# A change to a kernel

A Trainium2 kernel in raw Bass. Each change is traced through the code before it is run; then its result is given, and at the end why.

## The inputs

From the reference program:

~~~python
kernel_name = 'mk_sandwich_d1_jaxref_r4_c8a413'
~~~

The reference program's inputs, by name, type and shape:

~~~text
L0_attn_X: float32 [4, 1024, 256]
L0_attn_q1_w: float32 [256, 256]
L0_attn_k1_w: float32 [256, 256]
L0_attn_k2_w: float32 [256, 256]
L0_attn_gw_w: float32 [1, 16]
L0_attn_sw_w: float32 [1, 16]
L0_attn_c_proj_w: float32 [256, 256]
L0_ffn_wqkv: float32 [2, 256, 1536]
L0_ffn_q_scale: float32 [2, 64]
L0_ffn_k_scale: float32 [2, 64]
L0_ffn_wo: float32 [2, 512, 256]
L0_ffn_ln_g: float32 [2, 256]
L0_ffn_ln_b: float32 [2, 256]
L0_ffn_w1: float32 [2, 256, 1364]
L0_ffn_b1: float32 [2, 1364]
L0_ffn_w2: float32 [2, 682, 256]
L0_ffn_b2: float32 [2, 256]
~~~

## The kernel

This version passes the check below. Parts that the changes do not touch are left out, as marked.

~~~python
from contextlib import ExitStack
import concourse.bass as bass
from concourse import mybir
F32 = mybir.dt.float32
ALU = mybir.AluOpType
ACT = mybir.ActivationFunctionType
AX = mybir.AxisListType
P = 128
D = 256
KD = D // P
BATCH, SEQ = 4, 1024
CHUNKS = SEQ // P
UNITS = 2
PAIRS = BATCH // UNITS
LH, LD = 16, 16
LPAD = 32
LT = LH * LPAD // P
LPT = LH // LT
DEPTH = 2
AH, AD = 8, 64
INNER = AH * AD
AT = INNER // P
HID = 682
HT = (HID + P - 1) // P
HLAST = HID - (HT - 1) * P
QK_SCALE = 8.0
SLOT_OF = (0, 2, 1, 3)
MASKED = -1e30
EPS = 1e-5
LAYER_PE = ["hT", "qk", "v", "qkT", "sa", "sb", "pa", "pb", "av", "oT", "wo", "xs", "h2T", "w1g", "w1a", "w2"]
LAYER_ACT = ["hT", "xph", "qk", "sq", "v", "qkT", "ea", "eb", "pa", "oT", "xph2", "h2T", "gelu"]
LAYER_DVE = ["ss", "ss_clip", "t2", "rot", "sc8", "ma", "nba", "mb", "nbb", "pb", "rden", "on", "x",
             "st_a", "st_b", "ln_agg", "ln_eps", "hn", "hid", "x2"]
LAYER_POOL = ["tab", "t1", "rnorm", "kn", "ln_rstd", "xb2"]
def layered(names):
    return [f"{n}{l}" for l in range(DEPTH) for n in names]
PE_STEPS = ["xT", "qT", "kT", "tok", "cum", "s1a", "s1b", "o1", "shift", "s2a", "s2b", "o2", "OT", "cproj"] \
    + layered(LAYER_PE)
ACT_STEPS = ["XT_halo", "XT", "QT", "QmT", "KT", "K2T", "K2tok", "egate", "lnG", "eL", "O1p", "OT"] \
    + layered(LAYER_ACT)
DVE_STEPS = ["ln0_stats", "ln0_agg", "ln0_eps", "X", "Qm", "K2T", "Ktok", "rdot", "rsum", "K2tok", "gsum", "e1", "sig",
             "G", "R", "Lmin", "Lclip", "Gc", "rGc", "u", "A1a", "A1b", "O1", "dS1", "S1", "En", "En0",
             "A2a", "A2b", "O", "dS2", "S2", "lnc_stats", "lnc_agg", "lnc_eps", "lnc", "mid_x",
             "lnz_stats", "lnz_agg", "lnz_eps", "z"] + layered(LAYER_DVE) \
    + ["lnf_stats", "lnf_agg", "lnf_eps", "lnf", "out"]
POOL_STEPS = ["ln0_rstd", "gdot", "Vu", "acc", "lnc_rstd", "lnz_rstd"] + layered(LAYER_POOL) + ["lnf_rstd"]
LAYER_STAGES = ["h", "qk", "v", "rot", "qkT", "sa", "sb", "pa", "pb", "av", "oT", "wo", "xs", "h2T",
                "w1g", "w1a", "w2"]
STAGES = [(s, None) for s in ("load", "ln0", "xT", "qT", "kT", "tok", "cum", "s1a", "s1b", "o1", "shift",
                              "s2a", "s2b", "o2", "OT", "cproj")] \
    + [(s, l) for l in range(DEPTH) for s in LAYER_STAGES] + [("out", None)]
ORDER = [(s, l, u) for s, l in STAGES for u in range(UNITS)]
class Done:
    def __init__(self, sems, steps):
        assert len(set(steps)) == len(steps)
        self.sems, self.steps, self.at = sems, steps, {n: i + 1 for i, n in enumerate(steps)}
    def value(self, step, chunk):
        return chunk * len(self.steps) + self.at[step]
def build(nc, x, xpos, q1T, k1T, k2T, gw, sw, cT, wqkv, qs, ks, wo, lg, lb, w1, b1, w2, b2, out):
    with ExitStack() as ctx:
        def sb(name, *shape):
            return ctx.enter_context(nc.sbuf_tensor(name, [P, *shape], F32))
        def sem(name):
            return ctx.enter_context(nc.semaphore(name))
        ident, shift, last, tri, ones = (sb(n, P) for n in ("ident", "shift", "last", "tri", "ones"))
        band = sb("band", 2 * P)
        heads = sb("heads", LPT * LD)
# ... lines 68 to 72 left out
        cw = sb("cw", KD, D)
        wqkv_s = [sb(f"wqkv{l}", KD, 3 * INNER) for l in range(DEPTH)]
        wo_s = [sb(f"wo{l}", AT, D) for l in range(DEPTH)]
        w1_s = [sb(f"w1_{l}", KD, 2 * HID) for l in range(DEPTH)]
        w2_s = [sb(f"w2_{l}", HT, D) for l in range(DEPTH)]
        scales = [sb(f"scales{l}", 4, AD) for l in range(DEPTH)]
        lgc, lbc = ([sb(f"{n}{l}", KD) for l in range(DEPTH)] for n in ("lgc", "lbc"))
        b1a, b1g = ([sb(f"{n}{l}", HT) for l in range(DEPTH)] for n in ("b1a", "b1g"))
        b2b = [sb(f"b2b{l}", D) for l in range(DEPTH)]
        def per_unit(name, *shape):
            return [sb(f"{name}{u}", *shape) for u in range(UNITS)]
        xin, x1, X = per_unit("xin", D), per_unit("x1", D), per_unit("X", D)
        tab, tabl = per_unit("tab", 4, AD), per_unit("tabl", 4, AD)
        XT = per_unit("XT", KD, P + 1)
        big, mid = per_unit("big", 2048), per_unit("mid", 4 * (P + 1) * 2 + 2 * LT * P)
# ... lines 88 to 90 left out
        acc = per_unit("acc", LH)
        vcur, hT, hn, scr, scr2, xo = (per_unit(n, w) for n, w in (
            ("vcur", INNER), ("hT", D), ("hn", D), ("scr", D), ("scr2", D), ("xo", D)))
        prevK = [[sb(f"prevK{l}_{u}", AT, P) for u in range(UNITS)] for l in range(DEPTH)]
        prevV = [[sb(f"prevV{l}_{u}", INNER) for u in range(UNITS)] for l in range(DEPTH)]
        xph = [[sb(f"xph{l}_{u}", P) for u in range(UNITS)] for l in range(DEPTH)]
        xph2 = [[sb(f"xph2{l}_{u}", P) for u in range(UNITS)] for l in range(DEPTH)]
        st6 = per_unit("st6", 2, 6)
        mv = per_unit("mv", 2)
# ... lines 100 to 104 left out
        logG, lc, gc, rgc, uu = (per_unit(n, LH) for n in ("logG", "lc", "gc", "rgc", "uu"))
        ssq, rnorm = per_unit("ssq", 2 * AH), per_unit("rnorm", 2 * AH)
        sc8, mx, nb, den, rden = (per_unit(n, AH) for n in ("sc8", "mx", "nb", "den", "rden"))
        QT = [m[:, 0:516].rearrange("p (t n) -> p t n", t=LT) for m in mid]
        QmT = [m[:, 516:1032].rearrange("p (t n) -> p t n", t=LT) for m in mid]
        KT = [m[:, 1032:1544].rearrange("p (t n) -> p t n", t=LT) for m in mid]
        K2T = [m[:, 1544:2056].rearrange("p (t n) -> p t n", t=LT) for m in mid]
        qkraw = [m[:, 0:1024] for m in mid]
        qkrot = [m[:, 1024:2048] for m in mid]
        qkT = [m[:, 0:1024].rearrange("p (s t n) -> p s t n", s=2, t=AT) for m in mid]
        on = [m[:, 1024:1536] for m in mid]
        oT = [m[:, 1536:2048].rearrange("p (t n) -> p t n", t=AT) for m in mid]
        slA = [ctx.enter_context(nc.psum_tensor(f"slA{u}", [P, 1024], F32)) for u in range(UNITS)]
        slB = [ctx.enter_context(nc.psum_tensor(f"slB{u}", [P, 1024], F32)) for u in range(UNITS)]
        pe_done = Done([sem(f"pe_done{u}") for u in range(UNITS)], PE_STEPS)
        act_done = Done([sem(f"act_done{u}") for u in range(UNITS)], ACT_STEPS)
        dve_done = Done([sem(f"dve_done{u}") for u in range(UNITS)], DVE_STEPS)
        pool_done = Done([sem(f"pool_done{u}") for u in range(UNITS)], POOL_STEPS)
        x_in = [sem(f"x_in{u}") for u in range(UNITS)]
        kv_kept = [[sem(f"kv_kept{l}_{u}") for u in range(UNITS)] for l in range(DEPTH)]
        stored = [sem(f"stored{u}") for u in range(UNITS)]
        w_first, w_rest, stage_in, padded, made, made2 = (sem(n) for n in (
            "w_first", "w_rest", "stage_in", "padded", "made", "made2"))
        class Prog:
            def __init__(self, eng, done):
                self.eng, self.done, self.n = eng, done, [0] * UNITS
            def start(self, chunk, first):
                self.chunk, self.first, self.n = chunk, first, [0] * UNITS
            def wait(self, done, u, step):
                self.eng.wait_ge(done.sems[u], done.value(step, self.chunk))
            def wait_before(self, done, u, step):
                if not self.first:
                    self.eng.wait_ge(done.sems[u], done.value(step, self.chunk) - len(done.steps))
            def inc(self, u, step):
                assert self.done.steps[self.n[u]] == step, (self.done.steps[self.n[u]], step)
                self.n[u] += 1
                return self.done.sems[u], 1
        def walk(eng, prog, stage):
            with eng.Fori(0, PAIRS) as pair:
                for u in range(UNITS):
                    eng.wait_ge(stored[u], pair * CHUNKS * 16)
                prog.start(pair * CHUNKS, True)
                prog.pair, prog.c = pair, 0
                for s, l, u in ORDER:
                    stage(s, l, u)
                with eng.Fori(1, CHUNKS) as c:
                    prog.start(pair * CHUNKS + c, False)
                    prog.pair, prog.c = pair, c
                    for s, l, u in ORDER:
                        stage(s, l, u)
        block = ctx.enter_context(nc.Block())
        @block.sync
        def _(sp):
            def load(dst, src, s):
                sp.dma_start(dst, src).then_inc(s, 16)
            for i, w in enumerate((q1T, k1T, k2T)):
                load(big[0][:, 512 * i:512 * i + 512].rearrange("p (k n) -> p k n", k=KD),
                     w.rearrange("(k p) n -> p k n", p=P), stage_in)
            load(gwb[:, :], gw.partition_broadcast(P), w_first)
            load(swb[:, :], sw.partition_broadcast(P), w_first)
            load(cw[:, :, :], cT.rearrange("(k p) n -> p k n", p=P), w_first)
            for l in range(DEPTH):
                load(wqkv_s[l][:, :, :], wqkv[l].rearrange("(k p) n -> p k n", p=P), w_rest)
                load(wo_s[l][:, :, :], wo[l].rearrange("(k p) n -> p k n", p=P), w_rest)
                load(w1_s[l][:, :, :], w1[l].rearrange("(k p) n -> p k n", p=P), w_rest)
                load(w2_s[l][:, 0:HT - 1, :], w2[l, 0:(HT - 1) * P].rearrange("(k p) n -> p k n", p=P), w_rest)
                load(w2_s[l][0:HLAST, HT - 1, :], w2[l, (HT - 1) * P:HID], w_rest)
                for i, s in ((0, qs), (2, ks)):
                    row = s[l].rearrange("(a n) -> a n", a=1)
                    half = AD // 2
                    load(scales[l][:, i, :], row.partition_broadcast(P), w_rest)
                    load(scales[l][:, i + 1, 0:half], row[:, half:AD].partition_broadcast(P), w_rest)
                    load(scales[l][:, i + 1, half:AD], row[:, 0:half].partition_broadcast(P), w_rest)
                load(b2b[l][:, :], b2[l].rearrange("(a n) -> a n", a=1).partition_broadcast(P), w_rest)
                with nc.allow_non_contiguous_dma("bias columns, once"):
                    load(lgc[l][:, :], lg[l].rearrange("(k p) -> p k", p=P), w_rest)
                    load(lbc[l][:, :], lb[l].rearrange("(k p) -> p k", p=P), w_rest)
                    for dst, o in ((b1a, 0), (b1g, HID)):
                        load(dst[l][:, 0:HT - 1], b1[l, o:o + (HT - 1) * P].rearrange("(k p) -> p k", p=P), w_rest)
                        load(dst[l][0:HLAST, HT - 1:HT],
                             b1[l, o + (HT - 1) * P:o + HID].rearrange("(p k) -> p k", k=1), w_rest)
            prog = Prog(sp, None)
            def stage(s, l, u):
                if s == "load":
                    prog.wait_before(dve_done, u, "mid_x")
                    prog.wait_before(pool_done, u, f"tab{DEPTH - 1}")
                    row = (prog.pair * UNITS + u) * SEQ + prog.c * P
                    sp.dma_start(xin[u][:, :], x[bass.ds(row, P), :]).then_inc(x_in[u], 16)
                    sp.dma_start(tab[u][:, :, :].rearrange("p a n -> p (a n)"),
                                 xpos[bass.ds(prog.c * P, P), :]).then_inc(x_in[u], 16)
                if s == "oT":
                    prog.wait(pe_done, u, f"av{l}")
                    sp.dma_start(prevK[l][u][:, :, :], qkT[u][:, 1, :, :]).then_inc(kv_kept[l][u], 16)
                    sp.dma_start(prevV[l][u][:, :], vcur[u][:, :]).then_inc(kv_kept[l][u], 16)
            walk(sp, prog, stage)
            for u in range(UNITS):
                sp.wait_ge(stored[u], PAIRS * CHUNKS * 16)
                for l in range(DEPTH):
                    sp.wait_ge(kv_kept[l][u], PAIRS * CHUNKS * 32)
        @block.gpsimd
        def _(pool):
            g = nc.gpsimd
            for t, v in ((ident, 0.0), (shift, 0.0), (last, 0.0), (tri, 1.0), (ones, 1.0), (band, 0.0),
                         (row0, 1.0), (zero, 0.0), (mhalf, -0.5), (heads, 1.0)):
                g.memset(t[:, :], v).then_inc(made, 1)
            for t in (*Ktok, *K2tok, q1w, k1w, k2w):
                g.memset(t[:], 0.0).then_inc(made, 1)
            pool.wait_ge(made, 10 + 2 * UNITS + 3)
            def sel(t, pattern, base, mult, op, fill):
                g.affine_select(out=t, in_=t, pattern=pattern, base=base, channel_multiplier=mult,
                                compare_op=op, fill=fill).then_inc(made2, 1)
            sel(ident[:, :], [[-1, P]], 0, 1, ALU.not_equal, 1.0)
            sel(shift[:, :], [[-1, P]], 1, 1, ALU.not_equal, 1.0)
            sel(last[:, :], [[-1, P]], -(P - 1), 1, ALU.not_equal, 1.0)
            sel(tri[:, :], [[1, P]], 0, -1, ALU.is_ge, 0.0)
# ... lines 220 to 223 left out
            sel(hv, [[-LPAD, LPT], [0, LD]], 0, 1, ALU.is_ge, 0.0)
            pool.wait_ge(made2, 8)
            sel(hv, [[LPAD, LPT], [0, LD]], LPAD - 1, -1, ALU.is_ge, 0.0)
            pool.wait_ge(w_first, 16 * 3)
            pool.wait_ge(w_rest, 16 * 2 * 18)
            prog = Prog(pool, pool_done)
            W, WB, I = prog.wait, prog.wait_before, prog.inc
            def rstd_of(u, name):
                W(dve_done, u, name + "_eps")
                g.tensor_tensor(rstd[u][:, :], ve[u][:, :], mhalf[:, 0:1], ALU.pow).then_inc(*I(u, name + "_rstd"))
            def stage(s, l, u):
                if s == "ln0":
                    rstd_of(u, "ln0")
                elif s == "tok":
                    W(dve_done, u, "X")
                    g.tensor_tensor(scr2[u][:, :].rearrange("p (h d) -> p h d", h=LH),
                                    X[u][:, :].rearrange("p (h d) -> p h d", h=LH),
                                    gwb[:, None, :].to_broadcast([P, LH, LD]), ALU.mult).then_inc(*I(u, "gdot"))
                elif s == "cum":
                    W(dve_done, u, "u")
                    g.tensor_tensor(Vu[u][:, :].rearrange("p (h d) -> p h d", h=LH),
                                    X[u][:, :].rearrange("p (h d) -> p h d", h=LH),
                                    uu[u][:, :, None].to_broadcast([P, LH, LD]), ALU.mult).then_inc(*I(u, "Vu"))
                    prev = zero[:, 0:LH] if prog.first else acc[u][:, :]
                    g.tensor_tensor(acc[u][:, :], prev, logG[u][:, :], ALU.add).then_inc(*I(u, "acc"))
                elif s == "cproj":
                    rstd_of(u, "lnc")
                    rstd_of(u, "lnz")
                elif s == "h":
                    pool.wait_ge(x_in[u], (prog.chunk + 1) * 32)
                    g.tensor_tensor(tabl[u][:, :, :], tab[u][:, :, :], scales[l][:, :, :],
                                    ALU.mult).then_inc(*I(u, f"tab{l}"))
                elif s == "rot":
                    W(pool_done, u, f"tab{l}")
                    W(act_done, u, f"qk{l}")
                    g.tensor_tensor(qkrot[u].rearrange("p (s h d) -> p s h d", s=2, h=AH),
                                    qkraw[u].rearrange("p (s h d) -> p s h d", s=2, h=AH),
                                    tabl[u][:, 0:4:2, None, :].to_broadcast([P, 2, AH, AD]),
                                    ALU.mult).then_inc(*I(u, f"t1{l}"))
                    W(dve_done, u, f"ss_clip{l}")
                    g.tensor_tensor(rnorm[u][:, :], ssq[u][:, :], mhalf[:, :], ALU.pow).then_inc(*I(u, f"rnorm{l}"))
                    W(pool_done, u, f"rnorm{l}")
                    W(dve_done, u, f"rot{l}")
                    k = qkrot[u][:, INNER:2 * INNER].rearrange("p (h d) -> p h d", h=AH)
                    g.tensor_tensor(k, k, rnorm[u][:, AH:2 * AH, None].to_broadcast([P, AH, AD]),
                                    ALU.mult).then_inc(*I(u, f"kn{l}"))
                elif s == "xs":
                    W(dve_done, u, f"ln_eps{l}")
                    g.tensor_tensor(rstd[u][:, :], ve[u][:, :], mhalf[:, 0:1], ALU.pow).then_inc(*I(u, f"ln_rstd{l}"))
                elif s == "w1g":
                    W(act_done, u, f"xph2{l}")
                    W(dve_done, u, f"hn{l}")
                    g.tensor_tensor(X[u][:, :], X[u][:, :], b2b[l][:, :], ALU.add).then_inc(*I(u, f"xb2{l}"))
                elif s == "out":
                    rstd_of(u, "lnf")
            walk(pool, prog, stage)
        @block.scalar
        def _(act):
            def A(out_, in_, func, **kw):
                return nc.scalar.activation(out_, in_, func, **kw)
            act.wait_ge(stage_in, 48)
            act.wait_ge(made, 10 + 2 * UNITS + 3)
            for i, w in enumerate((q1w, k1w, k2w)):
                A(w[:, :, :, 0:LD], big[0][:, 512 * i:512 * i + 512].rearrange("p (k h d) -> p k h d", k=KD, h=LH),
                  ACT.Copy).then_inc(padded, 1)
            act.wait_ge(padded, 3)
            act.wait_ge(made2, 9)
            act.wait_ge(w_rest, 16 * 2 * 18)
            prog = Prog(act, act_done)
            W, WB, I = prog.wait, prog.wait_before, prog.inc
            def stage(s, l, u):
                if s == "ln0":
                    WB(pe_done, u, "tok")
                    halo = zero[:, 0:KD, None] if prog.first else XT[u][:, :, P:P + 1]
                    A(XT[u][:, :, 0:1], halo, ACT.Copy).then_inc(*I(u, "XT_halo"))
                elif s == "xT":
                    W(pe_done, u, "xT")
                    W(act_done, u, "XT_halo")
                    A(XT[u][:, :, 1:P + 1], slA[u][:, 0:D].rearrange("p (k n) -> p k n", k=KD),
                      ACT.Copy).then_inc(*I(u, "XT"))
                elif s == "qT":
                    W(pe_done, u, "qT")
                    q = slB[u][:, :].rearrange("p (t n) -> p t n", t=LT)[:, :, 0:P + 1]
                    A(QT[u], q, ACT.Copy).then_inc(*I(u, "QT"))
                    A(QmT[u], q, ACT.Copy, scale=-1.0 / LD ** 0.5).then_inc(*I(u, "QmT"))
                elif s == "kT":
                    W(pe_done, u, "kT")
                    A(KT[u], slA[u][:, 0:512].rearrange("p (t n) -> p t n", t=LT), ACT.Copy).then_inc(*I(u, "KT"))
                    A(K2T[u], slA[u][:, 512:1024].rearrange("p (t n) -> p t n", t=LT), ACT.Tanh,
                      scale=0.01 / D ** 0.5).then_inc(*I(u, "K2T"))
                elif s == "tok":
                    W(pe_done, u, "tok")
                    A(K2tok[u][:, :, 0:LD], slB[u][:, 512:512 + D].rearrange("p (h d) -> p h d", h=LH), ACT.Tanh,
                      scale=0.01 / D ** 0.5).then_inc(*I(u, "K2tok"))
                    W(dve_done, u, "gsum")
                    A(ez[u][:, :], zz[u][:, :], ACT.Exp, scale=-1.0).then_inc(*I(u, "egate"))
                elif s == "cum":
                    W(dve_done, u, "G")
                    A(logG[u][:, :], gr[u][:, 0:LH], ACT.Ln).then_inc(*I(u, "lnG"))
                elif s == "s1a":
                    W(dve_done, u, "Lclip")
                    A(gc[u][:, :], lc[u][:, :], ACT.Exp).then_inc(*I(u, "eL"))
                elif s == "shift":
                    W(pe_done, u, "shift")
                    A(O1p[u][:, :], O1[u][:, :], ACT.Copy).then_inc(*I(u, "O1p"))
                elif s == "OT":
# ... lines 330 to 335 left out
                elif s == "qk":
                    W(pe_done, u, f"qk{l}")
                    if l:
                        act.wait_ge(kv_kept[l - 1][u], (prog.chunk + 1) * 32)
                    A(qkraw[u], slA[u][:, :], ACT.Copy).then_inc(*I(u, f"qk{l}"))
                    A(big[u][:, 0:1024], slA[u][:, :], ACT.Square).then_inc(*I(u, f"sq{l}"))
                elif s == "v":
                    W(pe_done, u, f"v{l}")
                    if l:
                        act.wait_ge(kv_kept[l - 1][u], (prog.chunk + 1) * 32)
                    elif not prog.first:
                        act.wait_ge(kv_kept[DEPTH - 1][u], prog.chunk * 32)
                    A(vcur[u][:, :], slB[u][:, 0:INNER], ACT.Copy).then_inc(*I(u, f"v{l}"))
                elif s == "qkT":
                    W(pe_done, u, f"qkT{l}")
                    A(qkT[u].rearrange("p s t n -> p (s t n)"), slA[u][:, :], ACT.Copy).then_inc(*I(u, f"qkT{l}"))
                elif s in ("pa", "pb") or s in ("sa", "sb"):
                    if s in ("sa", "sb"):
# ... lines 354 to 366 left out
                elif s == "oT":
                    W(pe_done, u, f"oT{l}")
                    A(oT[u].rearrange("p t n -> p (t n)"), slB[u][:, 0:INNER], ACT.Copy).then_inc(*I(u, f"oT{l}"))
                elif s == "xs":
                    W(pe_done, u, f"xs{l}")
# ... lines 372 to 385 left out
                elif s == "out":
                    W(dve_done, u, "out")
                    row = (prog.pair * UNITS + u) * SEQ + prog.c * P
                    act.dma_start(out[bass.ds(row, P), :], xo[u][:, :]).then_inc(stored[u], 16)
            walk(act, prog, stage)
        @block.tensor
        def _(pe):
# ... lines 393 to 398 left out
            W, WB, I = prog.wait, prog.wait_before, prog.inc
            def scores(u, slot, k_rows, q_rows, q0, groups):
                for t in range(LT):
                    for i, g in enumerate(groups):
                        r = g * LPAD
                        ins = mm(slot[u][:, (i * LT + t) * P:(i * LT + t + 1) * P], k_rows[u][r:r + LPAD, t, :],
                                 q_rows[u][r:r + LPAD, t, q0:q0 + P], start=True, stop=True)
                return ins
# ... lines 407 to 423 left out
            def stage(s, l, u):
                A, B = slA[u], slB[u]
                if s == "xT":
                    W(dve_done, u, "X")
                    WB(dve_done, u, f"hid{DEPTH - 1}")
                    for k in range(KD):
                        ins = tr(A[:, k * P:(k + 1) * P], X[u][:, k * P:(k + 1) * P], ident[:, :])
                    ins.then_inc(*I(u, "xT"))
                elif s == "qT":
                    W(act_done, u, "XT")
                    WB(dve_done, u, f"x2{DEPTH - 1}")
                    for t in range(LT):
                        for k in range(KD):
                            ins = mm(B[:, t * 256:t * 256 + P + 1],
                                     q1w[:, k, t * LPT:(t + 1) * LPT, :].rearrange("p h d -> p (h d)"),
                                     XT[u][:, k, :], start=k == 0, stop=k == KD - 1)
                    ins.then_inc(*I(u, "qT"))
                elif s == "kT":
                    for i, (w, c0) in enumerate(((k1w, 1), (k2w, 0))):
                        for t in range(LT):
                            for k in range(KD):
                                ins = mm(A[:, 512 * i + t * P:512 * i + (t + 1) * P],
                                         w[:, k, t * LPT:(t + 1) * LPT, :].rearrange("p h d -> p (h d)"),
                                         XT[u][:, k, c0:c0 + P], start=k == 0, stop=k == KD - 1)
                    ins.then_inc(*I(u, "kT"))
                elif s == "tok":
                    W(dve_done, u, "Qm")
                    for i, (w, c0) in enumerate(((k1w, 1), (k2w, 0))):
                        for k in range(KD):
                            ins = mm(B[:, 512 * i:512 * i + D], XT[u][:, k, c0:c0 + P], w[:, k, :, 0:LD],
                                     start=k == 0, stop=k == KD - 1)
                    ins.then_inc(*I(u, "tok"))
                elif s == "cum":
                    W(act_done, u, "lnG")
                    W(act_done, u, "K2T")
                    ins = mm(A[:, 0:LH], tri[:, :], logG[u][:, :], start=True, stop=prog.first)
                    if not prog.first:
                        WB(pool_done, u, "acc")
                        ins = mm(A[:, 0:LH], ones[:, :], acc[u][:, :], start=False, stop=True)
                    ins.then_inc(*I(u, "cum"))
                elif s == "s1a":
                    W(dve_done, u, "Lmin")
                    scores(u, slA, KT, QT, 1, (0, 1)).then_inc(*I(u, "s1a"))
                elif s == "s1b":
                    W(dve_done, u, "K2tok")
                    scores(u, slB, KT, QT, 1, (2, 3)).then_inc(*I(u, "s1b"))
                elif s == "o1":
                    W(dve_done, u, "A1b")
                    W(pool_done, u, "Vu")
                    read_out(u, slA, QT, 1, S1, Vu, Ktok).then_inc(*I(u, "o1"))
                elif s == "shift":
                    W(dve_done, u, "O1")
                    ins = mm(B[:, 0:D], shift[:, :], O1[u][:, :], start=True, stop=prog.first)
                    if not prog.first:
                        ins = mm(B[:, 0:D], last[:, :], O1p[u][:, :], start=False, stop=True)
                    ins.then_inc(*I(u, "shift"))
                elif s == "s2a":
                    W(dve_done, u, "dS1")
# ... lines 482 to 521 left out
                elif s == "qkT":
                    W(pool_done, u, f"kn{l}")
                    W(act_done, u, f"sq{l}")
                    for i in range(2 * AT):
                        ins = tr(A[:, i * P:(i + 1) * P], qkrot[u][:, i * P:(i + 1) * P], ident[:, :])
                    ins.then_inc(*I(u, f"qkT{l}"))
                elif s in ("sa", "sb"):
                    if s == "sa":
                        W(act_done, u, f"qkT{l}")
                        if not prog.first:
                            pe.wait_ge(kv_kept[l][u], prog.chunk * 32)
                    else:
                        W(act_done, u, f"v{l}")
# ... lines 535 to 556 left out
                elif s == "av":
                    W(act_done, u, f"pa{l}")
                    W(dve_done, u, f"pb{l}")
                    for h in range(AH):
# ... lines 561 to 564 left out
                        ins = mm(o, big[u][:, 256 * h + P:256 * h + 256], vcur[u][:, h * AD:(h + 1) * AD],
                                 start=prog.first, stop=True)
                    ins.then_inc(*I(u, f"av{l}"))
                elif s == "oT":
                    W(dve_done, u, f"on{l}")
                    for t in range(AT):
                        ins = tr(B[:, t * P:(t + 1) * P], on[u][:, t * P:(t + 1) * P], ident[:, :])
                    ins.then_inc(*I(u, f"oT{l}"))
                elif s == "wo":
                    W(act_done, u, f"oT{l}")
# ... lines 575 to 607 left out
        def _(dve):
            v = nc.vector
            dve.wait_ge(made2, 9)
            dve.wait_ge(padded, 3)
            dve.wait_ge(w_first, 16 * 3)
            dve.wait_ge(w_rest, 16 * 2 * 18)
            prog = Prog(dve, dve_done)
            W, WB, I = prog.wait, prog.wait_before, prog.inc
            def heads_of(t, n):
                return t.rearrange("p (h d) -> p h d", h=n)
            def settle(u):
                v.memset(carry[u][:, :], 0.0)
            def ln_stats(u, src, name):
                v.bn_stats(st6[u][:, 0, :], src).then_inc(*I(u, name + "_stats"))
                W(dve_done, u, name + "_stats")
                settle(u)
                v.bn_aggr(mv[u][:, :], st6[u][:, 0, :]).then_inc(*I(u, name + "_agg"))
                W(dve_done, u, name + "_agg")
                v.tensor_scalar(ve[u][:, :], mv[u][:, 1:2], EPS, None, ALU.add).then_inc(*I(u, name + "_eps"))
            def ln_apply(u, dst, src, name, step):
                W(dve_done, u, name + "_eps")
                W(pool_done, u, name + "_rstd")
                v.tensor_scalar(dst, src, mv[u][:, 0:1], rstd[u][:, 0:1], ALU.subtract,
                                ALU.mult).then_inc(*I(u, step))
            def masked(u, slot, half, step):
                v.tensor_tensor(big[u][:, 1024 * half:1024 * half + 1024].rearrange("p (h n) -> p h n", h=8),
                                slot[u][:, :].rearrange("p (h n) -> p h n", h=8),
                                tri[:, None, :].to_broadcast([P, 8, P]), ALU.mult).then_inc(*I(u, step))
            def grow_state(u, state, n):
                ds = slA[u][:, 512:768].rearrange("p (t n) -> p t n", t=LT)
                hm = heads[:, None, :].to_broadcast([P, LT, LPT * LD])
                tmp = scr[u][:, :].rearrange("p (t n) -> p t n", t=LT)
                v.tensor_tensor(tmp, ds, hm, ALU.mult).then_inc(*I(u, f"dS{n}"))
                W(dve_done, u, f"dS{n}")
                if prog.first:
                    v.tensor_copy(state[u][:, :, :], tmp).then_inc(*I(u, f"S{n}"))
                else:
                    v.tensor_tensor(state[u][:, :, :], state[u][:, :, :], tmp, ALU.add).then_inc(*I(u, f"S{n}"))
            def stage(s, l, u):
                A, B = slA[u], slB[u]
                if s == "ln0":
                    dve.wait_ge(x_in[u], (prog.chunk + 1) * 32)
                    WB(dve_done, u, "lnf")
                    WB(act_done, u, f"gelu{DEPTH - 1}")
                    ln_stats(u, xin[u][:, :], "ln0")
                    ln_apply(u, X[u][:, :], xin[u][:, :], "ln0", "X")
                elif s == "qT":
                    W(act_done, u, "QmT")
                    q = B[:, :].rearrange("p (t n) -> p t n", t=LT)[:, :, 0:P + 1]
                    v.scalar_tensor_tensor(QmT[u], q, -0.02 / LD ** 0.5, QmT[u], ALU.mult,
                                           ALU.max).then_inc(*I(u, "Qm"))
                elif s == "kT":
                    W(act_done, u, "K2T")
                    k2 = K2T[u]
                    v.tensor_scalar(k2, k2, 0.5, 0.5, ALU.mult, ALU.add).then_inc(*I(u, "K2T"))
                elif s == "tok":
                    W(pe_done, u, "tok")
                    k = heads_of(B[:, 0:D], LH)
                    v.tensor_copy(Ktok[u][:, :, 0:LD], k).then_inc(*I(u, "Ktok"))
                    v.tensor_tensor(heads_of(scr[u][:, :], LH), k, swb[:, None, :].to_broadcast([P, LH, LD]),
                                    ALU.mult).then_inc(*I(u, "rdot"))
                    W(dve_done, u, "rdot")
# ... lines 670 to 673 left out
                    v.tensor_scalar(k2, k2, 0.5, 0.5, ALU.mult, ALU.add).then_inc(*I(u, "K2tok"))
                    W(pool_done, u, "gdot")
                    v.tensor_reduce(zz[u][:, 0:LH], heads_of(scr2[u][:, :], LH), AX.X,
                                    ALU.add).then_inc(*I(u, "gsum"))
                    W(act_done, u, "egate")
                    v.tensor_scalar(ez[u][:, :], ez[u][:, :], 1.0, None, ALU.add).then_inc(*I(u, "e1"))
                    W(dve_done, u, "e1")
                    v.reciprocal(sig[u][:, :], ez[u][:, :]).then_inc(*I(u, "sig"))
                    W(dve_done, u, "sig")
                    v.tensor_scalar(gr[u][:, 0:LH], sig[u][:, 0:LH], 1e-6, None, ALU.max).then_inc(*I(u, "G"))
                    v.tensor_tensor(gr[u][:, LH:2 * LH], zz[u][:, LH:2 * LH], sig[u][:, LH:2 * LH],
                                    ALU.mult).then_inc(*I(u, "R"))
                elif s == "cum":
                    W(pe_done, u, "cum")
                    v.tensor_scalar(lc[u][:, :], A[:, 0:LH], 30.0, None, ALU.min).then_inc(*I(u, "Lmin"))
                    W(dve_done, u, "Lmin")
                    v.tensor_scalar(lc[u][:, :], lc[u][:, :], -30.0, None, ALU.max).then_inc(*I(u, "Lclip"))
                    W(act_done, u, "eL")
                    v.tensor_scalar(gc[u][:, :], gc[u][:, :], 1e-6, None, ALU.add).then_inc(*I(u, "Gc"))
                    W(dve_done, u, "Gc")
                    v.reciprocal(rgc[u][:, :], gc[u][:, :]).then_inc(*I(u, "rGc"))
# ... lines 695 to 702 left out
                elif s == "o1":
                    W(pe_done, u, "o1")
                    v.tensor_tensor(heads_of(O1[u][:, :], LH), heads_of(A[:, 0:D], LH),
                                    gc[u][:, :, None].to_broadcast([P, LH, LD]), ALU.mult).then_inc(*I(u, "O1"))
                    grow_state(u, S1, 1)
                elif s == "shift":
# ... lines 709 to 723 left out
                elif s == "cproj":
# ... lines 725 to 727 left out
                    W(dve_done, u, "lnc")
                    v.tensor_tensor(x1[u][:, :], scr[u][:, :], xin[u][:, :], ALU.add).then_inc(*I(u, "mid_x"))
                    W(dve_done, u, "mid_x")
                    ln_stats(u, x1[u][:, :], "lnz")
                    ln_apply(u, X[u][:, :], x1[u][:, :], "lnz", "z")
                elif s == "rot":
# ... lines 734 to 736 left out
                    W(dve_done, u, f"ss{l}")
                    v.tensor_scalar(ssq[u][:, :], ssq[u][:, :], 1e-24, None, ALU.max).then_inc(*I(u, f"ss_clip{l}"))
                    W(pool_done, u, f"tab{l}")
                    raw = qkraw[u].rearrange("p (s h a d) -> p s h a d", s=2, h=AH, a=2)
# ... lines 741 to 773 left out
                elif s == "av":
                    v.reciprocal(rden[u][:, :], den[u][:, :]).then_inc(*I(u, f"rden{l}"))
                    W(dve_done, u, f"rden{l}")
                    W(pe_done, u, f"av{l}")
                    v.tensor_tensor(heads_of(on[u], AH), heads_of(A[:, 0:INNER], AH),
                                    rden[u][:, :, None].to_broadcast([P, AH, AD]), ALU.mult).then_inc(*I(u, f"on{l}"))
                elif s == "wo":
                    W(pe_done, u, f"wo{l}")
                    W(act_done, u, f"xph{l}")
                    v.tensor_tensor(X[u][:, :], X[u][:, :], A[:, 0:D], ALU.add).then_inc(*I(u, f"x{l}"))
                elif s == "xs":
# ... lines 785 to 791 left out
                    W(dve_done, u, f"ln_agg{l}")
                    v.tensor_scalar(ve[u][:, :], mv[u][:, 1:2], EPS, None, ALU.add).then_inc(*I(u, f"ln_eps{l}"))
                    W(pool_done, u, f"ln_rstd{l}")
                    v.tensor_scalar(hn[u][:, 0:P], X[u][:, 0:P], mv[u][:, 0:1], rstd[u][:, 0:1],
                                    ALU.subtract, ALU.mult)
                    v.tensor_scalar(hn[u][:, P:D], B[:, 0:P], mv[u][:, 0:1], rstd[u][:, 0:1],
                                    ALU.subtract, ALU.mult).then_inc(*I(u, f"hn{l}"))
                elif s == "w1a":
                    W(pe_done, u, f"w1a{l}")
                    W(act_done, u, f"gelu{l}")
                    for j in range(HT):
                        m = P if j < HT - 1 else HLAST
                        ins = v.scalar_tensor_tensor(big[u][0:m, 768 + j * P:768 + (j + 1) * P],
                                                     A[0:m, j * P:(j + 1) * P], b1a[l][0:m, j:j + 1],
                                                     big[u][0:m, j * P:(j + 1) * P], ALU.add, ALU.mult)
                    ins.then_inc(*I(u, f"hid{l}"))
                elif s == "w2":
                    W(pe_done, u, f"w2{l}")
                    W(pool_done, u, f"xb2{l}")
                    v.tensor_tensor(X[u][:, :], X[u][:, :], B[:, 0:D], ALU.add).then_inc(*I(u, f"x2{l}"))
                elif s == "out":
                    W(dve_done, u, f"x2{DEPTH - 1}")
                    ln_stats(u, X[u][:, :], "lnf")
                    ln_apply(u, scr[u][:, :], X[u][:, :], "lnf", "lnf")
                    W(dve_done, u, "lnf")
                    dve.wait_ge(stored[u], prog.chunk * 16)
                    v.tensor_tensor(xo[u][:, :], scr[u][:, :], x1[u][:, :], ALU.add).then_inc(*I(u, "out"))
            walk(dve, prog, stage)
def kernel(**inputs):
    import numpy as _np
    import concourse.bacc as _bacc
    from concourse import mybir as _mybir
    from concourse.bass_utils import run_bass_kernel_spmd as _run
    nc = _bacc.Bacc("TRN2", target_bir_lowering=False, num_devices=1)
    half_idx = _np.arange(0, AD, 2, dtype=_np.float64)
    t = _np.arange(SEQ, dtype=_np.float64)
    inv_freq = (1.0 / 10000.0 ** (half_idx / AD)).astype(_np.float32).astype(_np.float64)
    freqs = (t[:, None] * inv_freq[None, :]).astype(_np.float32).astype(_np.float64)
    freqs = _np.concatenate([freqs, freqs], axis=-1)
    base = (half_idx + 0.4 * AD) / (1.4 * AD)
    scale = base[None, :] ** ((t - SEQ // 2) / 64.0)[:, None]
    scale = _np.concatenate([scale, scale], axis=-1)
    sign = _np.concatenate([-_np.ones(AD // 2), _np.ones(AD // 2)])
    cos, sin = _np.cos(freqs), _np.sin(freqs) * sign
    xpos = _np.concatenate([cos * scale, sin * scale, cos / scale, sin / scale], axis=-1).astype(_np.float32)
    def arr(name):
        return _np.ascontiguousarray(inputs[name])
    data = {
        "x": arr("L0_attn_X").reshape(BATCH * SEQ, D), "xpos": xpos,
        "q1T": _np.ascontiguousarray(arr("L0_attn_q1_w").T), "k1T": _np.ascontiguousarray(arr("L0_attn_k1_w").T),
        "k2T": _np.ascontiguousarray(arr("L0_attn_k2_w").T),
        "gw": arr("L0_attn_gw_w"), "sw": arr("L0_attn_sw_w"),
        "cT": _np.ascontiguousarray(arr("L0_attn_c_proj_w").T),
        "wqkv": arr("L0_ffn_wqkv"), "qs": arr("L0_ffn_q_scale"), "ks": arr("L0_ffn_k_scale"),
        "wo": arr("L0_ffn_wo"), "lg": arr("L0_ffn_ln_g"), "lb": arr("L0_ffn_ln_b"),
        "w1": arr("L0_ffn_w1"), "b1": arr("L0_ffn_b1"), "w2": arr("L0_ffn_w2"), "b2": arr("L0_ffn_b2"),
    }
    args = [nc.dram_tensor(n, a.shape, _mybir.dt.from_np(a.dtype), kind="ExternalInput").ap()
            for n, a in data.items()]
    args.append(nc.dram_tensor("out", (BATCH * SEQ, D), F32, kind="ExternalOutput").ap())
    build(nc, *args)
    r = _run(nc, [data], core_ids=[0])
    return r.results[0]["out"].reshape(BATCH, SEQ, D)
~~~

## The check

Each version is built for the chip and then run in the instruction-level simulator with its race detector on. The run must end, and the outputs must be finite and agree with the reference within bounds. A version can fail by a data race, a semaphore race, a deadlock, NaN or inf, wrong values, a read of memory that it has not written, or a refusal by the build. The simulator fills memory that was never written with NaN and refuses most reads of bytes that still belong to an earlier tile.

## Change 1, to the kernel above

~~~diff
--- before.py
+++ after.py
@@ -46,7 +46,7 @@
 POOL_STEPS = ["ln0_rstd", "gdot", "Vu", "acc", "lnc_rstd", "lnz_rstd"] + layered(LAYER_POOL) + ["lnf_rstd"]
 LAYER_STAGES = ["h", "qk", "v", "rot", "qkT", "sa", "sb", "pa", "pb", "av", "oT", "wo", "xs", "h2T",
                 "w1g", "w1a", "w2"]
-STAGES = [(s, None) for s in ("load", "ln0", "xT", "qT", "kT", "tok", "cum", "s1a", "s1b", "o1", "shift",
+STAGES = [(s, None) for s in ("ln0", "xT", "qT", "kT", "tok", "cum", "s1a", "s1b", "o1", "shift",
                               "s2a", "s2b", "o2", "OT", "cproj")] \
     + [(s, l) for l in range(DEPTH) for s in LAYER_STAGES] + [("out", None)]
 ORDER = [(s, l, u) for s, l in STAGES for u in range(UNITS)]
@@ -120,7 +120,7 @@
         act_done = Done([sem(f"act_done{u}") for u in range(UNITS)], ACT_STEPS)
         dve_done = Done([sem(f"dve_done{u}") for u in range(UNITS)], DVE_STEPS)
         pool_done = Done([sem(f"pool_done{u}") for u in range(UNITS)], POOL_STEPS)
-        x_in = [sem(f"x_in{u}") for u in range(UNITS)]
+        x_in, tab_in = ([sem(f"{n}{u}") for u in range(UNITS)] for n in ("x_in", "tab_in"))
         kv_kept = [[sem(f"kv_kept{l}_{u}") for u in range(UNITS)] for l in range(DEPTH)]
         stored = [sem(f"stored{u}") for u in range(UNITS)]
         w_first, w_rest, stage_in, padded, made, made2 = (sem(n) for n in (
@@ -141,8 +141,6 @@
                 return self.done.sems[u], 1
         def walk(eng, prog, stage):
             with eng.Fori(0, PAIRS) as pair:
-                for u in range(UNITS):
-                    eng.wait_ge(stored[u], pair * CHUNKS * 16)
                 prog.start(pair * CHUNKS, True)
                 prog.pair, prog.c = pair, 0
                 for s, l, u in ORDER:
@@ -152,6 +150,10 @@
                     prog.pair, prog.c = pair, c
                     for s, l, u in ORDER:
                         stage(s, l, u)
+                for u in range(UNITS):
+                    eng.wait_ge(stored[u], pair * (CHUNKS * 16) + CHUNKS * 16)
+                    for l in range(DEPTH):
+                        eng.wait_ge(kv_kept[l][u], pair * (CHUNKS * 32) + CHUNKS * 32)
         block = ctx.enter_context(nc.Block())
         @block.sync
         def _(sp):
@@ -184,19 +186,32 @@
                         load(dst[l][0:HLAST, HT - 1:HT],
                              b1[l, o + (HT - 1) * P:o + HID].rearrange("(p k) -> p k", k=1), w_rest)
             prog = Prog(sp, None)
-            def stage(s, l, u):
-                if s == "load":
-                    prog.wait_before(dve_done, u, "mid_x")
-                    prog.wait_before(pool_done, u, f"tab{DEPTH - 1}")
-                    row = (prog.pair * UNITS + u) * SEQ + prog.c * P
-                    sp.dma_start(xin[u][:, :], x[bass.ds(row, P), :]).then_inc(x_in[u], 16)
-                    sp.dma_start(tab[u][:, :, :].rearrange("p a n -> p (a n)"),
-                                 xpos[bass.ds(prog.c * P, P), :]).then_inc(x_in[u], 16)
-                if s == "oT":
-                    prog.wait(pe_done, u, f"av{l}")
-                    sp.dma_start(prevK[l][u][:, :, :], qkT[u][:, 1, :, :]).then_inc(kv_kept[l][u], 16)
-                    sp.dma_start(prevV[l][u][:, :], vcur[u][:, :]).then_inc(kv_kept[l][u], 16)
-            walk(sp, prog, stage)
+            def load_x(u, pair, c):
+                sp.dma_start(xin[u][:, :], x[bass.ds((pair * UNITS + u) * SEQ + c * P, P), :]).then_inc(x_in[u], 16)
+            def load_tab(u, c):
+                sp.dma_start(tab[u][:, :, :].rearrange("p a n -> p (a n)"),
+                             xpos[bass.ds(c * P, P), :]).then_inc(tab_in[u], 16)
+            def chunk(pair, c, following):
+                prog.start(pair * CHUNKS + c, False)
+                for l in range(DEPTH):
+                    if l == 0 and following:
+                        for u in range(UNITS):
+                            prog.wait(dve_done, u, "mid_x")
+                            load_x(u, *following)
+                    for u in range(UNITS):
+                        prog.wait(pe_done, u, f"av{l}")
+                        sp.dma_start(prevK[l][u][:, :, :], qkT[u][:, 1, :, :]).then_inc(kv_kept[l][u], 16)
+                        sp.dma_start(prevV[l][u][:, :], vcur[u][:, :]).then_inc(kv_kept[l][u], 16)
+                        if l == DEPTH - 1 and following:
+                            prog.wait(pool_done, u, f"tab{l}")
+                            load_tab(u, following[1])
+            for u in range(UNITS):
+                load_x(u, 0, 0)
+                load_tab(u, 0)
+            for pair in range(PAIRS):
+                with sp.Fori(0, CHUNKS - 1) as c:
+                    chunk(pair, c, (pair, c + 1))
+                chunk(pair, CHUNKS - 1, (pair + 1, 0) if pair < PAIRS - 1 else None)
             for u in range(UNITS):
                 sp.wait_ge(stored[u], PAIRS * CHUNKS * 16)
                 for l in range(DEPTH):
@@ -250,7 +265,7 @@
                     rstd_of(u, "lnc")
                     rstd_of(u, "lnz")
                 elif s == "h":
-                    pool.wait_ge(x_in[u], (prog.chunk + 1) * 32)
+                    pool.wait_ge(tab_in[u], (prog.chunk + 1) * 16)
                     g.tensor_tensor(tabl[u][:, :, :], tab[u][:, :, :], scales[l][:, :, :],
                                     ALU.mult).then_inc(*I(u, f"tab{l}"))
                 elif s == "rot":
@@ -646,7 +661,7 @@
             def stage(s, l, u):
                 A, B = slA[u], slB[u]
                 if s == "ln0":
-                    dve.wait_ge(x_in[u], (prog.chunk + 1) * 32)
+                    dve.wait_ge(x_in[u], (prog.chunk + 1) * 16)
                     WB(dve_done, u, "lnf")
                     WB(act_done, u, f"gelu{DEPTH - 1}")
                     ln_stats(u, xin[u][:, :], "ln0")
@@ -814,7 +829,8 @@
                     ln_stats(u, X[u][:, :], "lnf")
                     ln_apply(u, scr[u][:, :], X[u][:, :], "lnf", "lnf")
                     W(dve_done, u, "lnf")
-                    dve.wait_ge(stored[u], prog.chunk * 16)
+                    if not prog.first:
+                        dve.wait_ge(stored[u], prog.chunk * 16)
                     v.tensor_tensor(xo[u][:, :], scr[u][:, :], x1[u][:, :], ALU.add).then_inc(*I(u, "out"))
             walk(dve, prog, stage)
 def kernel(**inputs):
~~~

### Trace

1. The diff, hunk by hunk.
   - `STAGES` loses "load", so `ORDER` starts at "ln0".
   - `tab_in[u]` is a new semaphore pair beside `x_in[u]`.
   - `walk` loses the `stored` waits at the head of a pair. It gains waits on `stored[u]` and `kv_kept[l][u]` at the tail, after the inner loop.
   - SP no longer uses `walk`. It loads `xin`/`tab` for chunk 0, then runs `chunk` over a Python-unrolled pair loop, prefetching `xin[u]` and `tab[u]` one chunk ahead.
   - Pool "h" waits `tab_in[u]` at (chunk+1)*16. DVE "ln0" waits `x_in[u]` at (chunk+1)*16.
   - DVE "out" waits `stored[u]` only when not `prog.first`.

2. "load" removal. The printed handlers of gpsimd, scalar and vector have no "load" branch, and the printed tensor chain starts `if s == "xT"`. `inc` asserts names from the step lists, and none of those contains "load". Only SP acted on it, and SP no longer walks `ORDER`. No step shifts.

3. Values of `x_in`. Each `load_x` adds 16.
   - Chunk 0: loaded before the loops, total 16. DVE waits (0+1)*16 = 16.
   - Chunk 4 (pair 0): loaded in SP's iteration c=3 with `following` = (0, 4), total 80. DVE waits 80.
   - Chunk 7: loaded at c=6, total 128. DVE waits 128.
   - Chunk 8: loaded by `chunk(0, 7, (1, 0))`, total 144. DVE waits (8+1)*16 = 144.
   - Chunk 15: loaded at pair 1, c=6, total 256, wait 256. The last call has `following` None, so no surplus load follows.
   - `tab_in` counts the same way: 16 before the loops, then one per chunk but the last.

   Counts match.

4. Rows. `load_x(u, 0, c+1)` reads row u*1024 + (c+1)*128, at c=6 row u*1024 + 896. For (1, 0), rows (2+u)*1024. For pair 1, u=1, c=6: 3072+896 = 3968, ending at 4096, the size of `x`. The table row is (c+1)*128, at most 896, and 0 for chunk 8. All in bounds, and the right data for each pair.

5. Does the early `xin` load overwrite something still read? It now goes out after `prog.wait(dve_done, u, "mid_x")` of the current chunk. Printed readers of `xin` are `ln_stats(u, xin...)`, `ln_apply(u, X..., xin...)` and the `mid_x` add itself. All are on DVE, whose queue is strict FIFO by the Trainium skill's PSUM page, and `mid_x` is incremented by the add that reads `xin`. After it, `ln_stats(u, x1...)` and the final residual add read `x1`. The old order also held SP behind `av1` before the next load. A read of `xin` between `mid_x` and `av1` would be newly exposed, but no printed line has one. Parts of the layer stages are left out. By the printed lines the access is closed by the `mid_x` wait.

6. The `tab` load. Pool reads `tab[u]` in `tabl = tab * scales[l]` for l=0 and l=1. SP waits `prog.wait(pool_done, u, f"tab{l}")` with l=1 before `load_tab`. The l=0 read is earlier on the same engine, and its `tab0` count is below that of `tab1`. Cores of Pool may run apart, yet pool's own `W(pool_done, u, "tab0")` in "rot" precedes the l=1 read. DVE's "rot" waits for pool's `tab{l}`, so its table input appears to be `tabl`; its lines 741 on are left out. Closed on the printed reader.

7. Did pool or DVE lose a needed wait by the split of 32 into 16 and 16? Pool "h" touches `tab`, `scales`, `tabl`, with `w_rest` awaited before the loops, so `tab_in` covers its only streaming input. DVE "ln0" touches `xin`. Two DMAs of one semaphore in flight could meet an early wait, which the Trainium skill's DMA page warns of. `load_x` for chunk c+1 follows `mid_x` of c, which follows DVE's wait for (c+1)*16, so at most one x load per unit is in flight. For `tab_in`, `load_tab` for c+1 follows `tab1` of c, after the `tab_in` wait. No semaphore race.

8. SP's copy of K and V. Each `kv_kept[l][u]` gains 32 per chunk, two DMAs, always awaited at the full multiple of 32. Is chunk c+1's pair issued before chunk c's has landed? SP waits `av{l}` of c+1. PE reaches it after `pe.wait_ge(kv_kept[l][u], prog.chunk * 32)` in "sa" when not first. When first (chunk 8) that wait is absent, but PE has passed the new tail wait 0*256 + 256 = 256 = 8*32. So the WAW on `prevK`/`prevV`, the ACT rewrite of `vcur` at chunk 8, and the increments are all ordered, more tightly than before.

9. Tail waits, values. Pair 0: `stored` ≥ 128, which is 8 stores of 16; `kv_kept` ≥ 256. Pair 1: 256 and 512. The final SP waits ask PAIRS*CHUNKS*16 = 256 and PAIRS*CHUNKS*32 = 512. Equal.

   Could a chunk 8 increment satisfy a late engine's wait for 128? Chunk 8's store needs DVE "out", which needs pool `lnf_rstd` and the PE and ACT steps of chunk 8, each after that engine's own tail waits. Chunk 8's `kv_kept` increments need PE `av`, fed by pool's `kn`, ACT's `pa` and DVE's `pb` of chunk 8. No overlap.

10. The removed head waits. At pair 0 they asked ≥ 0. At pair 1 they asked `stored` ≥ 128, and the tail of pair 0 now asks just that on the four walking engines, so `wait_before` being skipped under `first` keeps its cover. SP has no such wait. Its chunk 8 work is guarded by `mid_x`, `av` and `tab1` with real values: at chunk 7 `load_x(u,1,0)` waits `mid_x` at 7*len+at. Closed.

11. DVE "out" when first: for chunk 0 the old wait was 0, and `xo` was not yet stored. For chunk 8 the old wait was 8*16 = 128, which DVE's tail wait already met. Chunk 9 waits 144, unchanged.

12. Deadlock. SP's order per chunk is `mid_x` u0, `mid_x` u1, `av0` u0, u1, then `av1` u0, `tab1` u0, `av1` u1, `tab1` u1. What do the engines need from SP between these?
    - ACT "qk1"/"v1" wait `kv_kept[0]` at (chunk+1)*32, issued right after `av0`, before SP's `av1` wait.
    - `tab1` comes from "h" of l=1, which precedes `av1` and reads a table already loaded.
    - `mid_x` of u1 comes at "cproj", needing nothing of SP's in that chunk.
    - At the tail the engines wait for `kv_kept[1]` of chunk 7, which SP issues after `av1` of chunk 7, without asking anything of chunk 8. SP then stops at `mid_x` of chunk 8, whose inputs are already on their way.

    No cycle.

13. Build. `pair * CHUNKS + c` puts a Python int before a loop value, and `c + 1` is then multiplied by P. This is plain affine arithmetic, though the int-first form is not among the printed older lines. With c = 7 all are ints, and `bass.ds` gets an int. `Prog(sp, None)` only calls `start` and `wait`. Two more semaphores bring the listed total to 24. No buffer was added.

14. Weighing. No fault follows from the printed lines. The riskiest new access is the DMA into `xin[u]` while the layers of the same chunk still run. `prog.wait(dve_done, u, "mid_x")` closes it, since later lines use `x1`. The remainder is in left-out lines and the int-first loop arithmetic. The forecast is a pass.

Verdict before the run: it passes the check (chance of passing: 90 in 100).

### Result

The version failed with a data race.

~~~text
RaceCondition: Single-core race (core 0)
WRITE(mid0) without proper synchronization with prior op READ(mid0) that updates kv_kept1_0 to 16, but this WRITE only waited on kv_kept1_0 >= 0. The prior op is SDMA packets on HWDGE queue of SP (qSPDynamicHW) engines 0,1,2,3,4,5,6,7,8,9,10,11,12,13,14,15 (#52 on engine 0).
Prior Instruction I-138 :  SP DMACopy wait:S[pe_done0]>=R[SP_tmp_135] out=[dt.float32@prevK1_0_set:[[512, 128], [1, 512]]] in=[dt.float32@mid0_set+512:[[2056, 128], [1, 512]]] queue=qSPDynamicHW mode=Copy oob_is_err=True cce_op=AluOpType.bypass single_packet=False ant_dge_precooked=False  update:S[kv_kept1_0]+=16
Current Instruction I-943 : ACT Activation wait:S[pe_done0]>=R[Activation_tmp_940] out=[dt.float32@mid0_set:[[2056, 128], [1, 516]]] in=[dt.float32@slB0_set:[[1024, 128], [256, 4], [1, 129]], 0, 1, 0] func=ActivationFunctionType.Copy  update:S[act_done0]++1
~~~

## Trying a fix

The message pairs I-138, SP's copy of `qkT[u][:, 1, :, :]` at `mid0` 512 to 1023 into `prevK1_0`, with I-943, ACT's `QT` write of `mid0` 0 to 515. They share 512 to 515, and `QmT` then overwrites 516 on. Copy and writer both follow `av1`, but nothing orders their accesses. Formerly the next chunk's loads stood behind the copies on SP's queue. In each ring their writes came after the copy's read, and DVE's "ln0" wait on `x_in` led through `X`, `xT`, `XT` and `qT` to ACT. `load_x` now goes out before those copies; `load_tab` follows them but is awaited only in "h". ACT needs all `kv_kept[DEPTH - 1][u]` increments through chunk c-1, `prog.chunk * 32`, before `QT`. Waiting there keeps the early load. `vcur` and layer 0's `qkT` already have such waits; the tail covers chunk 8.

~~~diff
--- before.py
+++ after.py
@@ -319,4 +319,6 @@
                 elif s == "qT":
                     W(pe_done, u, "qT")
+                    if not prog.first:
+                        act.wait_ge(kv_kept[DEPTH - 1][u], prog.chunk * 32)
                     q = slB[u][:, :].rearrange("p (t n) -> p t n", t=LT)[:, :, 0:P + 1]
                     A(QT[u], q, ACT.Copy).then_inc(*I(u, "QT"))
~~~

At chunk 1 the wait asks 32, both copies of chunk 0, so the read of `mid0` has ended before `QT`, `QmT` and DVE's `Qm` write. SP issues those copies after `av1` of the old chunk and needs nothing of the new one, so no cycle appears. The next increments follow the new chunk's `av1`, which follows this wait. The remaining risk is another ordering that only the old load supplied, likely in a left-out line; a pass is expected. Chance of passing: 88 in 100.

The patched version passed the check.

The run confirms that the added wait closes the reported race and that no further fault shows; the patched version was not run on a chip. It cures the fault and keeps both the early `load_x` and the split semaphores. It gives up any overlap of ACT's "qT" writes with the last layer's two copies, the `prevV` one included, which does not read `mid`.

## Why change 1 failed

Within one ring, a later packet's write comes after an earlier packet's read, and the Trainium skill's DMA page says that a full completion count means all data landed. Before the change, the full `x_in` count therefore proved the copies' reads done. Nothing else did so before ACT's next `QT`, and after the change nothing did inside a pair. On a chip a late copy could store `QT` or `QmT` values as `prevK`. How often is not run.

The trace in hindsight. Step 8 stopped short. It cleared "the WAW on `prevK`/`prevV`, the ACT rewrite of `vcur` at chunk 8" and called them ordered "more tightly than before". They are ordered, but the tail waits tighten only the step from one pair to the next. It never asked who next overwrites the copy's other source, `qkT[u][:, 1, :, :]`. For that source the ordering within a pair had become looser.

Step 7 asked whether DVE lost a needed wait, but assumed that `x_in` protects only `xin`. Step 5 likewise looked only at what the moved load overwrites, not at what its completion had proved. Step 14 then named `xin` as the riskiest access, and its "No fault follows from the printed lines" was false.

The printed aliases `QT = [m[:, 0:516]...` and `qkT = [m[:, 0:1024]...`, with ACT "qT" holding no `kv_kept` wait, showed the hazard. ACT "v" does wait on `kv_kept[DEPTH - 1][u]` when not first, but after "qT"; PE "sa" also waits too late. The patched version asks that count before the first write. The value counts of steps 3 and 9 hold.

To carry over. When a prefetch DMA is moved ahead of other DMAs on its queue, list which of their reads its completion wait used to prove done in the rings they share. Check that each such source, aliases included, still has an ordering before its next overwrite.
